# Two local-attention transformer stacks joined by layer-normalized full attention

A Trainium2 kernel in raw Bass, and a series of changes to it. Each change is traced through the code, then its result is given.

The kernel runs a two-layer stack of windowed attention and a gated feed-forward block twice over four sequences, with a full attention stage before the second stack. Each engine has its own program, in which 128-row tiles pass skewed stages from `LOAD` to `FFN_IN`, and a feed-forward burst runs once per eight tiles. `sp` issues the DMAs: it loads `x_att` and `h` from the DRAM buffer `stream`, moves parts of `v_own` and `x_mid`, and stores `x_new` into the next layer of `stream` in two halves per burst. Counting semaphores order the engines against each other. `s_st` counts the `zeros` store and the halves that `store` writes into `stream`, and `s_w` counts the constant loads.

## The inputs

The reference program's inputs, by name, type and shape:

~~~text
L0_attn_input_sequence: float32 [4, 1024, 128]
L0_attn_Wk: float32 [128, 128]
L0_attn_bk: float32 [128]
L0_attn_gk: float32 [128]
L0_attn_betak: float32 [128]
L0_attn_Wq: float32 [128, 128]
L0_attn_bq: float32 [128]
L0_attn_gq: float32 [128]
L0_attn_betaq: float32 [128]
L0_attn_Wv: float32 [128, 128]
L0_attn_bv: float32 [128]
L0_attn_gv: float32 [128]
L0_attn_betav: float32 [128]
L0_ffn_wqkv: float32 [2, 128, 1536]
L0_ffn_q_scale: float32 [2, 64]
L0_ffn_k_scale: float32 [2, 64]
L0_ffn_wo: float32 [2, 512, 128]
L0_ffn_ln_g: float32 [2, 128]
L0_ffn_ln_b: float32 [2, 128]
L0_ffn_w1: float32 [2, 128, 682]
L0_ffn_b1: float32 [2, 682]
L0_ffn_w2: float32 [2, 341, 128]
L0_ffn_b2: float32 [2, 128]
~~~

## The kernel

This version passes the check below. Parts that the changes do not touch are left out, as marked.

~~~python
from contextlib import ExitStack
import numpy as np
import concourse.bass as bass
from concourse import mybir
ALU = mybir.AluOpType
ACT = mybir.ActivationFunctionType
AX = mybir.AxisListType.X
F32 = mybir.dt.float32
BF16 = mybir.dt.bfloat16
P = 128
DIM = 128
HEADS = 8
DH = 64
WIN = 64
INNER = HEADS * DH
HID = DIM * 4 * 2 // 3
DEPTH = 2
SEQS = 4
SLEN = 1024
TILES = SLEN // P
ITERS = DEPTH * SEQS
NT = ITERS * TILES
PAIRS = HEADS // 2
CH = [(0, 128), (128, 128), (256, HID - 256)]
EPS = 1e-5
QK_SCALE = float(DH) ** 0.5
HALF = TILES // 2
LOAD, TH, QKV, TQK, ATT, WO, FFN_IN = 0, 1, 2, 3, 4, 5, 6
BURST = TILES + FFN_IN - 1
LAST = (ITERS - 1) * TILES + BURST
class Tile:
    def __init__(self, it, c, stack):
        self.it, self.c = it, c
        self.i = c % TILES
        self.first = stack * NT
    def count(self, back=0, every=1, unit=1):
        c = self.c - back + self.first
        k = (c // every + 1) * unit
        return k if self.it is None else self.it * (TILES // every * unit) + k
    def loads(self):
        k = self.c // TILES
        layer = (k if self.it is None else self.it + k) // SEQS
        return layer + (self.first // NT * DEPTH + 1)
def need(eng, sem, count):
    if not isinstance(count, int) or count > 0:
        eng.wait_ge(sem, count)
def pipeline(eng, step, stack):
    def tile_of(it, g):
        def f(skew):
            c = g - skew
            if it is None and not 0 <= c < NT:
                return None
            return Tile(it, c, stack)
        return f
    def burst_of(it, g):
        if (g - BURST) % TILES or (it is None and g < BURST):
            return None
        n = (g - BURST) // TILES + stack * ITERS
        return n if it is None else it + n
    for g in range(TILES):
        step(tile_of(None, g), burst_of(None, g))
    with eng.Fori(1, ITERS) as it:
        for j in range(TILES):
            step(tile_of(it, j), burst_of(it, j))
    for g in range(NT, LAST + 1):
        step(tile_of(None, g), burst_of(None, g))
def build(nc, x_in, w_attn, b_attn, kq_gain, v_gain, wqkv, qk_gain, wo_in, ln_gb, w1_in, b1_in, w2_in,
          b2_in, rope_in, mask_in, ident_in, out):
    stream = nc.dram_tensor("stream", [DEPTH + 1, SEQS, SLEN + 1, DIM], F32, kind="Internal").ap()
    mid = nc.dram_tensor("mid", [SEQS, SLEN, DIM], F32, kind="Internal").ap()
    with ExitStack() as ctx:
        def sb(name, shape, dt=F32):
            return ctx.enter_context(nc.sbuf_tensor(name, shape, dt))
        def ps(name, cols):
            return ctx.enter_context(nc.psum_tensor(name, [P, cols], F32))
        def sem(name):
            return ctx.enter_context(nc.semaphore(name))
        def sems(name, n):
            return [sem(f"{name}{k}") for k in range(n)]
# ... lines 80 to 82 left out
        mask_b = sb("mask_b", [P, 2, P], BF16)
        zeros = sb("zeros", [P, DIM])
        mhalf = sb("mhalf", [P, 24])
        epsilon = sb("epsilon", [P, 24])
        gain8 = sb("gain8", [P, HEADS])
        w_qkv = sb("w_qkv", [P, 3 * INNER])
        w_o = sb("w_o", [P, PAIRS, DIM])
        w_1raw = sb("w_1raw", [P, DEPTH, 2 * HID])
        w_1all = sb("w_1all", [P, DEPTH, 2 * HID])
        w_1 = sb("w_1", [P, 2 * HID])
        w_2 = sb("w_2", [P, 3, DIM])
        ln_gb_sb = sb("ln_gb_sb", [P, 2, DEPTH])
        b_1raw = sb("b_1raw", [P, DEPTH, 6])
        b_1all = sb("b_1all", [P, DEPTH, 6])
        b_1 = sb("b_1", [P, 6])
        b_2all = sb("b_2all", [P, DEPTH, DIM])
        b_2 = sb("b_2", [P, DIM])
        gains = sb("gains", [P, DEPTH, 2, 2, DH])
        rope_all = sb("rope_all", [P, DEPTH, TILES, 2, 2, DH])
        rope = sb("rope", [P, TILES, 2, 2, DH])
        w_kqv = sb("w_kqv", [P, 3, DIM])
# ... lines 104 to 155 left out
        QK = ps("QK", 1024)
        VB = ps("VB", 512)
        SC = ps("SC", 1024)
        TT = ps("TT", 1024)
        OB = ps("OB", 512)
        s_w = sem("s_w")
        s_zero = sem("s_zero")
        s_cast = sem("s_cast")
# ... lines 164 to 171 left out
        s_h = sems("s_h", 4)
        s_th = sem("s_th")
        s_hT = sem("s_hT")
        s_q = sem("s_q")
# ... lines 176 to 204 left out
        s_y = sem("s_y")
        s_xm = sem("s_xm")
        s_xb2 = sem("s_xb2")
        s_h2 = sems("s_h2", 4)
# ... lines 209 to 219 left out
        s_xn = sem("s_xn")
        s_st = sem("s_st")
        g_ld = sem("g_ld")
        g_x1 = sem("g_x1")
# ... lines 224 to 230 left out
        g_yT = sem("g_yT")
        g_pr = sem("g_pr")
        g_z = sem("g_z")
        g_zn = sem("g_zn")
        g_vg = sem("g_vg")
        g_tk = sem("g_tk")
        g_kT = sem("g_kT")
        g_s = sem("g_s")
        g_mx = sem("g_mx")
        g_nm = sem("g_nm")
        g_p = sem("g_p")
        g_tp = sem("g_tp")
        g_pTv = sem("g_pTv")
        g_pTa = sem("g_pTa")
        g_o = sem("g_o")
        g_rl = sem("g_rl")
        g_x2 = sem("g_x2")
        g_sto = sem("g_sto")
        block = ctx.enter_context(nc.Block())
        def banks(k):
            src = TT if k % 2 == 0 else QK
            return src[:, 0:512], src[:, 512:1024]
        def qk(ap):
            return ap.rearrange("p (t h d) -> p t h d", t=2, d=DH)
        def rows(ap):
            return ap.rearrange("(t p) c -> p t c", p=P)
        def stack_done(eng, stack):
            eng.wait_ge(s_st, (stack + 1) * ITERS * 32 + 16)
        @block.sync
        def _(sp):
            for dst, src in ((ident[:], ident_in), (mask_f[:], mask_in), (rope_all[:, 0], rope_in),
                             (rope_all[:, 1], rope_in), (w_1raw[:], w1_in.rearrange("l c n -> c l n")),
                             (w_kqv[:], w_attn), (kq_gb[:], kq_gain), (ln_gb_sb[:], ln_gb),
                             (b_kqv[:], b_attn.partition_broadcast(P)),
                             (v_gb[:], v_gain.partition_broadcast(P)),
                             (b_2all[:], b2_in.partition_broadcast(P)),
                             (gains[:, :, :, 0, :], qk_gain.partition_broadcast(P)),
                             (gains[:, :, :, 1, 0:32], qk_gain[:, :, 32:64].partition_broadcast(P)),
                             (gains[:, :, :, 1, 32:64], qk_gain[:, :, 0:32].partition_broadcast(P))):
                sp.dma_start(dst, src).then_inc(s_w, 16)
            sp.dma_start(b_1raw[:], b1_in).then_inc(s_w, 16)
            sp.wait_ge(s_zero, ZEROED)
            sp.dma_start(stream[:, :, 0, :].rearrange("l s c -> (l s) c"), zeros[0:(DEPTH + 1) * SEQS, :]).then_inc(s_st, 16)
            for s in range(SEQS):
                need(sp, g_y, s)
                sp.dma_start(x_att[:], rows(x_in[s])).then_inc(g_ld, 16)
                sp.wait_ge(g_y, s + 1)
                sp.dma_start(rows(stream[0, s, 1:, :]), x_new[:]).then_inc(g_sto, 16)
            sp.wait_ge(g_sto, 16 * SEQS)
            sp.wait_ge(s_w, N_CONST)
            sp.wait_ge(s_st, 16)
            sp.wait_ge(s_fold, 3)
            sp.wait_ge(s_b1, 1)
            def load_rope(l, i):
                sp.dma_start(rope[:, i], rope_all[:, l, i]).then_inc(s_rope[i], 16)
            def load_ffn(l):
                sp.dma_start(w_1[:], w_1all[:, l]).then_inc(s_ffnw, 16)
                sp.dma_start(b_1[:], b_1all[:, l]).then_inc(s_ffnw, 16)
                sp.dma_start(b_2[:], b_2all[:, l]).then_inc(s_ffnw, 16)
                for c, (at, n) in enumerate(CH):
                    sp.dma_start(w_2[0:n, c, :], w2_in[l, at:at + n, :]).then_inc(s_ffnw, 16)
            def load_qkv(l):
                sp.dma_start(w_qkv[:], wqkv[l]).then_inc(s_qkvw, 16)
            def load_wo(l):
                sp.dma_start(w_o[:], wo_in[l].rearrange("(c p) n -> p c n", p=P)).then_inc(s_wow, 16)
            def loads(t, l, s):
                i, k = t.i, t.i % 4
                base = P * i
                sp.dma_start(x_att[:, i, :], stream[l, s, base + 1:base + 1 + P, :]).then_inc(s_x[i], 16)
                sp.dma_start(h[:, k, 0:64], stream[l, s, base + 1:base + 1 + P, 0:64]).then_inc(s_h[k], 16)
                sp.dma_start(h[:, k, 64:128], stream[l, s, base:base + P, 64:128]).then_inc(s_h[k], 16)
            def moves(tile):
                if t := tile(QKV):
                    a, k = t.i % 2, t.i % 4
                    need(sp, s_vown, t.count())
                    sp.dma_start(v_prev[0:64, k, :], v_own[0:64, k, :]).then_inc(s_vlo[a], 16)
                    sp.dma_start(v_prev[64:128, (k + 1) % 4, :], v_own[64:128, k, :]).then_inc(s_vup[a], 16)
                if t := tile(WO):
                    i, k = t.i, t.i % 4
                    need(sp, s_xm, t.count())
                    sp.dma_start(h2[:, k, 0:64], x_mid[:, i, 0:64]).then_inc(s_h2[k], 16)
                    sp.dma_start(h2[1:128, k, 64:128], x_mid[0:127, i, 64:128]).then_inc(s_h2[k], 16)
                    before = x_mid[127:128, i - 1, 64:128] if i else zeros[0:1, 0:64]
                    sp.dma_start(h2[0:1, k, 64:128], before).then_inc(s_h2[k], 16)
            def store(l, s, n):
                for half in range(2):
                    need(sp, s_xn, n * 2 + (half + 1))
                    a, b = half * HALF, (half + 1) * HALF
                    sp.dma_start(rows(stream[l + 1, s, 1 + a * P:1 + b * P, :]), x_new[:, a:b, :]).then_inc(s_st, 16)
            def stack(k):
                first = k * ITERS
                def iteration(it, c, l, s, lb, sb_, at=(), after_burst=None):
                    for j in range(TILES):
                        def tile(skew):
                            n = j - skew + c
                            return Tile(it, n, k) if it is not None or 0 <= n < NT else None
                        if l is not None:
                            if not isinstance(l, int) or l > 0:
                                if j == 0:
                                    need(sp, s_st, (first - 1 + (c // TILES if it is None else it)) * 32 + 16)
                            loads(tile(0), l, s)
                        for when, do in at:
                            if when == j:
                                do()
                        moves(tile)
                        if j == BURST - TILES and lb is not None:
                            store(lb, sb_, (c // TILES if it is None else it) - 1 + first)
                            if after_burst:
                                after_burst()
                def wait_tile(s_, n, unit=1):
                    need(sp, s_, (n + k * NT + 1) * unit)
                load_qkv(0)
                for i in range(TILES):
                    load_rope(0, i)
                load_wo(0)
                load_ffn(0)
                iteration(None, 0, 0, 0, None, None)
                with sp.Fori(1, SEQS - 1) as it:
                    iteration(it, 0, 0, it, 0, it - 1)
                m = (SEQS - 1) * TILES
                def rope_after(i):
                    def do():
                        wait_tile(s_rot, m + i)
                        load_rope(1, i)
                    return do
                iteration(None, m, 0, SEQS - 1, 0, SEQS - 2,
                          [(i + 3, rope_after(i)) for i in range(TILES - 3)])
                def after_qkv():
                    wait_tile(s_v, m + TILES - 1)
                    load_qkv(1)
                def after_wo():
                    wait_tile(s_y, m + TILES - 1)
                    load_wo(1)
                iteration(None, m + TILES, 1, 0, 0, SEQS - 1,
                          [(0, rope_after(5)), (1, rope_after(6)), (2, after_qkv), (2, rope_after(7)), (5, after_wo)],
                          lambda: load_ffn(1))
                with sp.Fori(SEQS + 1, ITERS) as it:
                    iteration(it, 0, 1, it - SEQS, 1, it - SEQS - 1)
                for g in range(NT, LAST + 1):
                    moves(lambda skew: Tile(None, g - skew, k) if 0 <= g - skew < NT else None)
                store(1, SEQS - 1, first + ITERS - 1)
            stack(0)
            stack_done(sp, 0)
            with sp.Fori(0, SEQS) as s:
                need(sp, g_sto, (s * 2 + SEQS) * 16)
                sp.dma_start(x_att[:], rows(x_in[s])).then_inc(g_ld, 16)
                sp.dma_start(x_b2[:], rows(stream[DEPTH, s, 1:, :])).then_inc(g_ld, 16)
                need(sp, g_x2, (s + 1) * TILES)
                sp.dma_start(rows(mid[s]), x_2[:]).then_inc(g_sto, 16)
                need(sp, g_y, SEQS + (s + 1) * 2)
                sp.dma_start(rows(stream[0, s, 1:, :]), x_new[:]).then_inc(g_sto, 16)
            need(sp, g_sto, SEQS * 3 * 16)
            stack(1)
            stack_done(sp, 1)
            for s in range(SEQS):
                if s:
                    need(sp, g_x2, SEQS * TILES + s)
                sp.dma_start(x_att[:], rows(mid[s])).then_inc(g_ld, 16)
                sp.dma_start(x_b2[:], rows(stream[DEPTH, s, 1:, :])).then_inc(g_ld, 16)
                need(sp, g_x2, SEQS * TILES + s + 1)
                sp.dma_start(rows(out[s]), x_new[:]).then_inc(g_sto, 16)
                need(sp, g_sto, (SEQS * 3 + s + 1) * 16)
        @block.tensor
        def _(pe):
            mm = nc.tensor.matmul
            def transpose(dst, src):
                return nc.tensor.transpose(dst, src, ident[:])
            pe.wait_ge(s_w, N_CONST)
            pe.wait_ge(s_cast, 2)
            for l in range(DEPTH):
                for g in range(2):
                    for c, (at, n) in enumerate(CH):
# ... lines 403 to 406 left out
            pe.wait_ge(s_b1, 1)
            def step(stack):
                def f(tile, burst):
                    if t := tile(QKV):
# ... lines 411 to 437 left out
                    if t := tile(TH):
                        pe.wait_ge(s_h[t.i % 4], t.count(every=4, unit=32))
                        need(pe, s_vown, t.count(back=1))
                        need(pe, s_hT, t.count(back=1))
                        transpose(VB[:, 0:P], h[:, t.i % 4, :]).then_inc(s_th, 1)
                    if t := tile(FFN_IN):
                        pe.wait_ge(s_h2n, t.count())
                        if t2 := tile(QKV):
                            pe.wait_ge(s_vown, t2.count())
                        else:
                            pe.wait_ge(s_h2T, t.count(back=1))
                        transpose(VB[:, P:2 * P], h2n[:, t.i % 2, :]).then_inc(s_th2, 1)
                    if t := tile(ATT):
                        b = t.i % 2
                        pe.wait_ge(s_pTv, t.count())
                        pe.wait_ge(s_pTa, t.count())
                        need(pe, s_xm, t.count(back=1))
                        pe.wait_ge(s_vlo[b], t.count(every=2, unit=16))
                        if t.it is not None or t.c > 0:
                            pe.wait_ge(s_vup[1 - b], t.count(back=1, every=2, unit=16))
                        for w, v in ((0, v_prev), (1, v_own)):
# ... lines 459 to 476 left out
                    if t := tile(TQK):
                        i, b = t.i, t.i % 2
                        need(pe, s_p, t.count(back=1))
                        m = 1 if i == 0 else 0
                        for bank in range(2):
                            mm(SC[:, bank * 512:bank * 512 + 512], ident_b[:],
# ... lines 483 to 497 left out
                        last.then_inc(s_s, 1)
                    if burst is not None:
                        ffn(tile, burst)
                return f
            def ffn(tile, n):
# ... lines 503 to 510 left out
                def w1_pair(k):
                    half, c = divmod(k, 3)
                    at, m = CH[c]
                    a, g = banks(k)
                    if k >= 2:
                        pe.wait_ge(s_act2, n * 6 + (k - 1))
                    rhs = h2T[:, half * 512:half * 512 + 512]
                    mm(g[0:m], w_1[:, HID + at:HID + at + m], rhs, start=True, stop=True)
                    mm(a[0:m], w_1[:, at:at + m], rhs, start=True, stop=True).then_inc(s_w1, 1)
                def w2_half(half):
                    dst = VB if half == 0 else OB
                    pe.wait_ge(s_act2, n * 6 + (3 * half + 3))
                    if half == 0:
# ... lines 524 to 541 left out
            with pe.Fori(0, SEQS) as s:
# ... lines 543 to 559 left out
                for i in range(TILES + 1):
                    if i < TILES:
                        dst = QK if i % 2 else SC
                        if i >= 2:
                            pe.wait_ge(g_p, s * TILES + (i - 1))
# ... lines 565 to 568 left out
                    if i:
# ... lines 570 to 581 left out
                        if k == 0:
                            pe.wait_ge(g_vg, s * 2 + 2)
                        dst = OB if k % 2 else VB
                        src = pT2 if k % 2 else pT
                        for m in range(TILES):
                            last = mm(dst[:, 0:DIM], src[:, m, :], v_g[:, m, :], start=(m == 0), stop=(m == TILES - 1))
# ... lines 588 to 591 left out
        def _(dve):
            v = nc.vector
            v.memset(zeros[:], 0.0).then_inc(s_zero, 1)
            v.memset(v_prev[:], 0.0).then_inc(s_zero, 1)
            v.memset(kT[:], 0.0).then_inc(s_zero, 1)
# ... lines 597 to 599 left out
            v.memset(gain8[:], QK_SCALE).then_inc(s_zero, 1)
            dve.wait_ge(s_w, N_CONST)
            v.tensor_copy(ident_b[:], ident[:]).then_inc(s_cast, 1)
            v.tensor_copy(mask_b[:], mask_f[:]).then_inc(s_cast, 1)
            for l in range(DEPTH):
                v.tensor_tensor(rope_all[:, l].rearrange("p t a b d -> p t (a b d)"),
                                rope_all[:, l].rearrange("p t a b d -> p t (a b d)"),
# ... lines 607 to 609 left out
            dve.wait_ge(s_zero, ZEROED)
            for l in range(DEPTH):
                for c in range(6):
                    n = CH[c % 3][1]
# ... lines 614 to 616 left out
            def stats(src, n, slot0=0):
                for k in range(n):
                    last = v.bn_stats(st_g[:, slot0 + k, :], src(k))
                return last
            def stats_fence(n):
                dve.wait_ge(g_st, n * 2 - 1)
                v.tensor_copy(fence[:], zeros[:, 0:1]).then_inc(g_st, 1)
            def aggregate(n):
                for k in range(n):
                    last = v.bn_aggr(mv_g[:, k, :], st_g[:, k, :])
                return last
            def layer_norm(src, dst, n_st, n_rs):
                stats(lambda k: src[:, k, :], TILES).then_inc(g_st, 1)
                stats_fence(n_st)
                aggregate(TILES).then_inc(g_mv, 1)
                dve.wait_ge(g_rs, n_rs)
                for k in range(TILES):
                    last = v.tensor_scalar(dst[:, k, :], src[:, k, :], mv_g[:, k, 0:1], rs_g[:, k:k + 1],
                                           ALU.subtract, ALU.mult)
                return last
# ... lines 637 to 640 left out
            def step(tile, burst):
# ... lines 642 to 682 left out
                if t := tile(WO):
# ... lines 684 to 686 left out
                    need(dve, s_xb2, t.count(back=2))
                    v.tensor_tensor(x_mid[:, i, :], OB[:, 0:DIM], x_att[:, i, :], ALU.add).then_inc(s_xm, 1)
                if t := tile(ATT):
                    dve.wait_ge(s_tp, t.count())
# ... lines 691 to 694 left out
                    dve.wait_ge(s_sq, t.count())
                    need(dve, s_rn, t.count(back=2))
                    v.tensor_reduce(norm2[:, b, :], sq[:].rearrange("p (h d) -> p h d", d=DH), AX, ALU.add).then_inc(s_n2, 1)
                    dve.wait_ge(s_n2, t.count())
                    v.tensor_scalar(clip2[:, b, :], norm2[:, b, :], 1e-24, None, ALU.max).then_inc(s_cl, 1)
                if t := tile(ATT):
                    b = t.i % 2
                    v.reciprocal(rsums[:, b, :], psums[:, b, :]).then_inc(s_rsum, 1)
                    dve.wait_ge(s_rsum, t.count())
                    dve.wait_ge(s_o, t.count())
                    need(dve, s_to, t.count(back=1))
                    v.tensor_tensor(o_n[:].rearrange("q (h d) -> q h d", h=HEADS),
                                    OB[:, :].rearrange("q (h d) -> q h d", h=HEADS),
                                    rsums[:, b, :].unsqueeze(2).to_broadcast([P, HEADS, DH]), ALU.mult).then_inc(s_on, 1)
                if burst is not None:
                    n = burst
                    for k in range(6):
                        half, c = divmod(k, 3)
                        m = CH[c][1]
                        dve.wait_ge(s_gelu, n * 6 + (k + 1))
                        v.scalar_tensor_tensor(out=act2[0:m, half, c, :], in0=banks(k)[0][0:m], scalar=b_1[0:m, c:c + 1],
                                               in1=gelu[0:m, k % 2, :], op0=ALU.add, op1=ALU.mult).then_inc(s_act2, 1)
                        if k == 3 or k == 5:
                            half = k // 4
                            dve.wait_ge(s_w2, n * 2 + (half + 1))
                            if half == 0:
                                dve.wait_ge(s_xb2, tile(FFN_IN).count())
                                dve.wait_ge(s_st, n * 32 + 16)
                            src = (VB if half == 0 else OB)[:, :].rearrange("p (t c) -> p t c", t=HALF)
                            v.tensor_tensor(x_new[:, half * HALF:half * HALF + HALF, :], src,
                                            x_b2[:, half * HALF:half * HALF + HALF, :], ALU.add).then_inc(s_xn, 1)
            pipeline(dve, step, 0)
            stack_done(dve, 0)
            with dve.Fori(0, SEQS) as s:
                dve.wait_ge(g_ld, s * 32 + (SEQS * 16 + 32))
                dve.wait_ge(g_sto, (s * 2 + SEQS) * 16)
                v.scalar_tensor_tensor(out=x_mid[:].rearrange("p t c -> p (t c)"), in0=x_b2[:].rearrange("p t c -> p (t c)"),
                                       scalar=0.5, in1=x_att[:].rearrange("p t c -> p (t c)"),
                                       op0=ALU.mult, op1=ALU.add).then_inc(g_x1, 1)
                dve.wait_ge(g_x1, s + 1)
                layer_norm(x_mid, x_new, s * 3 + (SEQS + 1), s * 3 + (SEQS + 1)).then_inc(g_y, 1)
                z = act2[:].rearrange("p a b c -> p (a b c)").rearrange("p (i m) -> p i m", i=TILES)
                for i in range(TILES):
                    dve.wait_ge(g_pr, s * TILES + (i + 1))
                    v.tensor_tensor(z[:, i, :], QK[:, i % 2 * 512:i % 2 * 512 + 384], b_kqv[:], ALU.add).then_inc(g_z, 1)
                dve.wait_ge(g_z, s * TILES + TILES)
                stats(lambda k: z[:, k % 8, k // 8 * DIM:k // 8 * DIM + DIM], 24).then_inc(g_st, 1)
                stats_fence(s * 3 + (SEQS + 2))
                aggregate(24).then_inc(g_mv, 1)
                dve.wait_ge(g_rs, s * 3 + (SEQS + 2))
                for k in range(24):
                    zz = z[:, k % 8, k // 8 * DIM:k // 8 * DIM + DIM]
                    last = v.tensor_scalar(zz, zz, mv_g[:, k, 0:1], rs_g[:, k:k + 1], ALU.subtract, ALU.mult)
                last.then_inc(g_zn, 1)
                for i in range(TILES + 1):
                    if i < TILES:
                        b = i % 2
                        dve.wait_ge(g_s, s * TILES + (i + 1))
                        v.tensor_reduce(mx_g[:, b:b + 1], (QK if b else SC)[:, :], AX, ALU.max).then_inc(g_mx, 1)
                        dve.wait_ge(g_mx, s * TILES + (i + 1))
                        v.tensor_scalar(nm_g[:, b:b + 1], mx_g[:, b:b + 1], -1.0, None, ALU.mult).then_inc(g_nm, 1)
                    if i:
# ... lines 757 to 759 left out
                        if k >= 2:
                            dve.wait_ge(g_o, s * TILES + (k - 1))
                        v.tensor_copy((pT2 if b else pT)[:, 0:4, :],
                                      TT[:, 0:512].rearrange("k (h q) -> k h q", h=4)).then_inc(g_pTv, 1)
                        v.reciprocal(rl_g[:, b:b + 1], sm_g[:, b:b + 1]).then_inc(g_rl, 1)
                        dve.wait_ge(g_rl, s * TILES + (k + 1))
                        dve.wait_ge(g_o, s * TILES + (k + 1))
                        if k == 0:
                            dve.wait_ge(g_xy, s + 1)
                        v.scalar_tensor_tensor(out=x_2[:, k, :], in0=(OB if b else VB)[:, 0:DIM], scalar=rl_g[:, b:b + 1],
                                               in1=sq[:, k * DIM:k * DIM + DIM], op0=ALU.mult, op1=ALU.add).then_inc(g_x2, 1)
                dve.wait_ge(g_x2, s * TILES + TILES)
# ... lines 772 to 780 left out
        def _(act):
            def copy(dst, src):
                return nc.scalar.activation(dst, src, ACT.Copy)
            def step(tile, burst):
# ... lines 785 to 794 left out
                if t := tile(QKV):
                    b = t.i % 2
                    act.wait_ge(s_v, t.count())
                    need(act, s_o, t.count(back=3))
                    if t.it is not None or t.c >= 2:
                        act.wait_ge(s_vlo[b], t.count(back=2, every=2, unit=16))
                        act.wait_ge(s_vup[b], t.count(back=2, every=2, unit=16))
# ... lines 802 to 810 left out
                if t := tile(TH):
                    act.wait_ge(s_th, t.count())
                    if t2 := tile(FFN_IN):
                        act.wait_ge(s_th2, t2.count())
# ... lines 815 to 828 left out
                if t := tile(ATT):
                    act.wait_ge(s_to, t.count())
                    need(act, s_y, t.count(back=1))
                    copy(oT[:], OB[:].rearrange("d (c t) -> d c t", c=PAIRS)).then_inc(s_oT, 1)
                if burst is not None:
                    n = burst
                    for k in range(6):
# ... lines 836 to 845 left out
            with act.Fori(0, SEQS) as s:
# ... lines 847 to 852 left out
                for i in range(TILES + 1):
                    if i < TILES:
                        b = i % 2
                        act.wait_ge(g_nm, s * TILES + (i + 1))
                        if i >= 2:
                            act.wait_ge(g_tp, s * TILES + (i - 1))
                            act.wait_ge(g_rl, s * TILES + (i - 1))
                        nc.scalar.activation(probs[:, b].rearrange("p a b -> p (a b)"), (QK if b else SC)[:], ACT.Exp,
                                             bias=nm_g[:, b:b + 1], accum_out=sm_g[:, b:b + 1]).then_inc(g_p, 1)
                    if i:
# ... lines 863 to 865 left out
                        if k >= 2:
                            act.wait_ge(g_o, s * TILES + (k - 1))
                        copy((pT2 if b else pT)[:, 4:8, :],
                             TT[:, 512:1024].rearrange("k (h q) -> k h q", h=4)).then_inc(g_pTa, 1)
            pipeline(act, step, 1)
        @block.gpsimd
        def _(pool):
            g = nc.gpsimd
            pool.wait_ge(s_w, N_CONST)
            for l in range(DEPTH):
                last = g.tensor_scalar(w_1all[:, l, :], w_1raw[:, l, :], ln_gb_sb[:, 0, l:l + 1], None, ALU.mult)
            last.then_inc(s_fold, 1)
            pool.wait_ge(s_zero, ZEROED)
            def rstd(n, mv_count, ve_count):
                need(pool, g_mv, mv_count)
                g.tensor_tensor(ve_g[:, 0:n], mv_g[:, 0:n, 1], epsilon[:, 0:n], ALU.add).then_inc(g_ve, 1)
                pool.wait_ge(g_ve, ve_count)
                g.tensor_tensor(rs_g[:, 0:n], ve_g[:, 0:n], mhalf[:, 0:n], ALU.pow).then_inc(g_rs, 1)
            for s in range(SEQS):
                rstd(TILES, s + 1, s + 1)
            def step(tile, burst):
                if t := tile(FFN_IN):
                    i, b = t.i, t.i % 2
                    if i == 0:
                        pool.wait_ge(s_ffnw, t.loads() * 96)
                        k = t.count(back=TILES, every=TILES, unit=2)
                        need(pool, s_xn, k)
                    pool.wait_ge(s_xm, t.count())
                    g.tensor_tensor(x_b2[:, i, :], x_mid[:, i, :], b_2[:], ALU.add).then_inc(s_xb2, 1)
                    need(pool, s_mv2, t.count())
                    g.tensor_tensor(ve2[:, b, :], mv2[:, b, 1:2], epsilon[:, 0:1], ALU.add).then_inc(s_ve2, 1)
                    pool.wait_ge(s_ve2, t.count())
                    g.tensor_tensor(rstd2[:, b, :], ve2[:, b, :], mhalf[:, 0:1], ALU.pow).then_inc(s_rs2, 1)
                if t := tile(QKV):
                    b = t.i % 2
                    pool.wait_ge(s_rot, t.count())
                    need(pool, s_tqk, t.count(back=2))
                    g.tensor_tensor(q_r[:, b, :], rope_c[:, 0:512], rope_s[:, 0:512], ALU.add).then_inc(s_qr, 1)
                    need(pool, s_kr, t.count(back=1))
                    g.tensor_tensor(k_a[:], rope_c[:, 512:1024], rope_s[:, 512:1024], ALU.add).then_inc(s_ka, 1)
                    pool.wait_ge(s_cl, t.count())
                    g.tensor_tensor(rnorm[:, b, :], clip2[:, b, :], mhalf[:, 0:16], ALU.pow).then_inc(s_rn, 1)
                    pool.wait_ge(s_rn, t.count())
                    pool.wait_ge(s_ka, t.count())
                    g.tensor_tensor(k_r[:, b, :].rearrange("p (h d) -> p h d", h=HEADS),
                                    k_a[:].rearrange("p (h d) -> p h d", h=HEADS),
                                    rnorm[:, b, 8:16].unsqueeze(2).to_broadcast([P, HEADS, DH]), ALU.mult).then_inc(s_kr, 1)
                    need(pool, s_p, t.count(back=2))
                    g.tensor_tensor(qgain[:, b, :], rnorm[:, b, 0:8], gain8[:], ALU.mult).then_inc(s_qg, 1)
            pipeline(pool, step, 0)
            stack_done(pool, 0)
            with pool.Fori(0, SEQS) as s:
                rstd(TILES, s * 3 + (SEQS + 1), s * 3 + (SEQS + 1))
                pool.wait_ge(g_y, s * 2 + (SEQS + 1))
                g.tensor_tensor(sq[:], x_mid[:].rearrange("p t c -> p (t c)"), x_new[:].rearrange("p t c -> p (t c)"),
                                ALU.add).then_inc(g_xy, 1)
                rstd(24, s * 3 + (SEQS + 2), s * 3 + (SEQS + 2))
                pool.wait_ge(g_zn, s + 1)
                z = act2[:].rearrange("p a b c -> p (a b c)").rearrange("p (i m) -> p i m", i=TILES)
                vz = z[:, :, 2 * DIM:3 * DIM]
                g.tensor_tensor(x_b2[:], vz, v_gb[:, 0:1, :].to_broadcast([P, TILES, DIM]), ALU.mult).then_inc(g_vg, 1)
                pool.wait_ge(g_vg, s * 2 + 1)
                g.tensor_tensor(v_g[:], x_b2[:], v_gb[:, 1:2, :].to_broadcast([P, TILES, DIM]), ALU.add).then_inc(g_vg, 1)
                rstd(TILES, s * 3 + (SEQS + 3), s * 3 + (SEQS + 3))
            pipeline(pool, step, 1)
ZEROED = 7
N_CONST = 15 * 16
def tables():
    f = np.float32
    half_idx = np.arange(0, DH, 2, dtype=f)
    inv_freq = (f(1.0) / np.power(f(10000.0), half_idx / f(DH))).astype(f)
    t = np.arange(SLEN, dtype=f)
    ang = (t[:, None] * inv_freq[None, :]).astype(f)
    base = ((half_idx + f(0.4 * DH)) / f(1.4 * DH)).astype(f)
    power = ((t - f(SLEN // 2)) / f(WIN // 2)).astype(f)
    scale = np.power(base[None, :], power[:, None]).astype(f)
    cos, sin = np.cos(ang), np.sin(ang)
    rope = np.zeros((SLEN, 2, 2, DH), f)
    for m, sc in ((0, scale), (1, f(1.0) / scale)):
        rope[:, m, 0, :32] = rope[:, m, 0, 32:] = cos * sc
        rope[:, m, 1, :32] = -sin * sc
        rope[:, m, 1, 32:] = sin * sc
    rope = rope.reshape(TILES, P, 2, 2, DH).transpose(1, 0, 2, 3, 4)
    r = np.arange(WIN)[:, None]
    c = np.arange(WIN)[None, :]
    own, prev = (c <= r), (c >= r)
    allowed = np.zeros((2, P, P), bool)
    allowed[:, :64, :64] = own
    allowed[:, 64:, :64] = prev
    allowed[0, :64, 64:] = prev
    allowed[:, 64:, 64:] = own
    mask = np.where(allowed, 0.0, -1e30).astype(f).transpose(1, 0, 2)
    return (np.ascontiguousarray(rope), np.ascontiguousarray(mask), np.eye(P, dtype=f))
def kernel(**inputs):
# ... lines 960 to 962 left out
    A, L = "L0_attn_", "L0_ffn_"
    rope, mask, ident = tables()
    b1 = np.zeros((DEPTH, 2, 3 * P), a[L + "b1"].dtype)
    b1[:, :, :HID] = a[L + "b1"].reshape(DEPTH, 2, HID)
    b1 = b1.reshape(DEPTH, 6, P).transpose(2, 0, 1)
    arrays = {
        "x_in": a[A + "input_sequence"],
        "w_attn": np.stack([a[A + "Wk"], a[A + "Wq"], a[A + "Wv"]], axis=1),
        "b_attn": np.concatenate([a[A + "bk"], a[A + "bq"], a[A + "bv"]]),
        "kq_gain": np.stack([a[A + "gk"], a[A + "betak"], a[A + "gq"], a[A + "betaq"]], axis=1),
        "v_gain": np.stack([a[A + "gv"], a[A + "betav"]]),
        "wqkv": a[L + "wqkv"],
        "qk_gain": np.stack([a[L + "q_scale"], a[L + "k_scale"]], axis=1),
        "wo_in": a[L + "wo"],
        "ln_gb": np.stack([a[L + "ln_g"].T, a[L + "ln_b"].T], axis=1),
        "w1_in": a[L + "w1"], "b1_in": b1, "w2_in": a[L + "w2"], "b2_in": a[L + "b2"],
        "rope_in": rope, "mask_in": mask, "ident_in": ident,
# ... lines 980 to 982 left out
    args = [nc.dram_tensor(k, v.shape, mybir.dt.from_np(v.dtype), kind="ExternalInput").ap() for k, v in arrays.items()]
    out = nc.dram_tensor("out", [SEQS, SLEN, DIM], F32, kind="ExternalOutput").ap()
# ... lines 985 to 988 left out
~~~

## The check

Each version is built for the chip and then run in the instruction-level simulator with its race detector on. The run must end, and the outputs must be finite and agree with the reference within bounds. A version can fail by a data race (a PSUM bank conflict among them), a semaphore race, a deadlock, NaN or inf, wrong values, a read of memory that it has not written, or a refusal by the build. The simulator fills memory that was never written with NaN and refuses most reads of bytes that still belong to an earlier tile.

## Change 1, to the kernel above

~~~diff
--- before.py
+++ after.py
@@ -255,7 +255,7 @@
         def rows(ap):
             return ap.rearrange("(t p) c -> p t c", p=P)
         def stack_done(eng, stack):
-            eng.wait_ge(s_st, (stack + 1) * ITERS * 32 + 16)
+            eng.wait_ge(s_st, (stack + 1) * ITERS * 32)
         @block.sync
         def _(sp):
             for dst, src in ((ident[:], ident_in), (mask_f[:], mask_in), (rope_all[:, 0], rope_in),
~~~

The change lowers the `s_st` count that `stack_done` waits for by 16, for every engine that calls it. Two things are to be checked: whether both halves of the last `store` have landed in `stream[DEPTH, SEQS - 1]` before `sp` loads it into `x_b2`, and whether that `store` has finished reading `x_new` before `layer_norm` on `dve` writes it.

`sp` closes stack 0 with `store(1, SEQS - 1, first + ITERS - 1)`. The `zeros` store and seven earlier stores give 16 + 224 = 240, half 0 brings 256 and half 1 brings 272. `sp` loads `stream[DEPTH, 3]` in trip 3, behind a `g_sto` wait at 160 that takes in six later stores. Each spans 128 partitions and so all 16 DMA engines, and the Trainium skill, "DMA: Bandwidth & Descriptors", states that an engine's semaphore increment lands only after its earlier writes. Both halves have landed there.

`layer_norm` follows the `g_ld` wait of `dve` at 96, whose two newest loads were issued behind the store on the same 16 engines, so `x_new` has been read.

What decides is the wait itself. `stack_done(pool, 0)` now asks for 256. Half 0 meets it, and half 1, issued on `s_xn` at 16 with no order against that wait, raises the same semaphore and can meet it too. A second update that can meet a wait and has no order against it is a semaphore race, although the data at both places would be whole on a chip.

Verdict: it fails with a semaphore race.

Result: the version failed with a semaphore race.

~~~text
SemaphoreRace: SP (I-786) increments semaphore 182:s_st from 256 to 272 and is not ordered after Pool (I-8568)'s wait for it >= 256, which can be met by SP (I-784) (incremented it to 256) and also by this update: on hardware the wait may pass after either.
~~~

## Change 2, to the kernel above

~~~diff
--- before.py
+++ after.py
@@ -255,7 +255,7 @@
         def rows(ap):
             return ap.rearrange("(t p) c -> p t c", p=P)
         def stack_done(eng, stack):
-            eng.wait_ge(s_st, (stack + 1) * ITERS * 32 + 16)
+            eng.wait_ge(s_st, (stack + 1) * ITERS * 32)
         @block.sync
         def _(sp):
             for dst, src in ((ident[:], ident_in), (mask_f[:], mask_in), (rope_all[:, 0], rope_in),
@@ -270,7 +270,7 @@
                 sp.dma_start(dst, src).then_inc(s_w, 16)
             sp.dma_start(b_1raw[:], b1_in).then_inc(s_w, 16)
             sp.wait_ge(s_zero, ZEROED)
-            sp.dma_start(stream[:, :, 0, :].rearrange("l s c -> (l s) c"), zeros[0:(DEPTH + 1) * SEQS, :]).then_inc(s_st, 16)
+            sp.dma_start(stream[:, :, 0, :].rearrange("l s c -> (l s) c"), zeros[0:(DEPTH + 1) * SEQS, :]).then_inc(s_w, 16)
             for s in range(SEQS):
                 need(sp, g_y, s)
                 sp.dma_start(x_att[:], rows(x_in[s])).then_inc(g_ld, 16)
@@ -278,7 +278,6 @@
                 sp.dma_start(rows(stream[0, s, 1:, :]), x_new[:]).then_inc(g_sto, 16)
             sp.wait_ge(g_sto, 16 * SEQS)
             sp.wait_ge(s_w, N_CONST)
-            sp.wait_ge(s_st, 16)
             sp.wait_ge(s_fold, 3)
             sp.wait_ge(s_b1, 1)
             def load_rope(l, i):
@@ -327,7 +326,7 @@
                         if l is not None:
                             if not isinstance(l, int) or l > 0:
                                 if j == 0:
-                                    need(sp, s_st, (first - 1 + (c // TILES if it is None else it)) * 32 + 16)
+                                    need(sp, s_st, (first - 1 + (c // TILES if it is None else it)) * 32)
                             loads(tile(0), l, s)
                         for when, do in at:
                             if when == j:
@@ -719,7 +718,10 @@
                             dve.wait_ge(s_w2, n * 2 + (half + 1))
                             if half == 0:
                                 dve.wait_ge(s_xb2, tile(FFN_IN).count())
-                                dve.wait_ge(s_st, n * 32 + 16)
+                                if isinstance(n, int):
+                                    need(dve, s_st, n * 32)
+                                else:
+                                    dve.wait_ge(s_st, n * 32)
                             src = (VB if half == 0 else OB)[:, :].rearrange("p (t c) -> p t c", t=HALF)
                             v.tensor_tensor(x_new[:, half * HALF:half * HALF + HALF, :], src,
                                             x_b2[:, half * HALF:half * HALF + HALF, :], ALU.add).then_inc(s_xn, 1)
@@ -929,7 +931,7 @@
                 rstd(TILES, s * 3 + (SEQS + 3), s * 3 + (SEQS + 3))
             pipeline(pool, step, 1)
 ZEROED = 7
-N_CONST = 15 * 16
+N_CONST = 16 * 16
 def tables():
     f = np.float32
     half_idx = np.arange(0, DH, 2, dtype=f)
~~~

The change moves the increment of the `zeros` store into `stream` from `s_st` to `s_w`, raises `N_CONST` by 16, and takes 16 off the remaining `s_st` counts. Two things are to be checked: whether every `s_st` wait still covers the same `store` halves as before, and whether all `ZEROED` increments of `s_zero` come without any engine first passing `s_w` at `N_CONST`.

`s_st` is now raised only by the halves of `store`, 16 each, so store n takes it from `n * 32` to `n * 32 + 32`. `dve` asks for `n * 32` before burst n writes `x_new`, which is both halves of stores 0 to n - 1. Store n itself waits for the `s_xn` that this burst raises. `sp` asks for 96 before the first layer 1 loads, three whole stores, and `stack_done` asks for 256 and 512, eight and sixteen. For burst 0 the count is 0 and no `store` precedes it.

The `zeros` store is the sixteenth DMA on `s_w`, after fourteen in the loop and `b_1raw`, so 256 is reached. It is issued once `s_zero` stands at 7. The printed memsets that raise `s_zero`, from `zeros` to `gain8`, stand on `dve` above `dve.wait_ge(s_w, N_CONST)`. `sp` issues the store above its own `s_w` wait, and passing that wait means that row 0 of `stream` is filled before `loads` runs.

Verdict: it passes the check.

Result: the version passed the check.

## Change 3, to the kernel above

~~~diff
--- before.py
+++ after.py
@@ -278,7 +278,6 @@
                 sp.dma_start(rows(stream[0, s, 1:, :]), x_new[:]).then_inc(g_sto, 16)
             sp.wait_ge(g_sto, 16 * SEQS)
             sp.wait_ge(s_w, N_CONST)
-            sp.wait_ge(s_st, 16)
             sp.wait_ge(s_fold, 3)
             sp.wait_ge(s_b1, 1)
             def load_rope(l, i):
@@ -295,6 +294,9 @@
                 sp.dma_start(w_o[:], wo_in[l].rearrange("(c p) n -> p c n", p=P)).then_inc(s_wow, 16)
             def loads(t, l, s):
                 i, k = t.i, t.i % 4
+                x_att_read, h_read = t.count(back=TILES), t.count(back=4)
+                need(sp, s_th, h_read)
+                need(sp, s_xm, x_att_read)
                 base = P * i
                 sp.dma_start(x_att[:, i, :], stream[l, s, base + 1:base + 1 + P, :]).then_inc(s_x[i], 16)
                 sp.dma_start(h[:, k, 0:64], stream[l, s, base + 1:base + 1 + P, 0:64]).then_inc(s_h[k], 16)
~~~

The change removes the `s_st` wait before the first stack and makes `loads` wait on `s_th` and `s_xm` before it refills `h` and `x_att`. Two things are to be checked: whether the `zeros` store has landed in row 0 of `stream` before `loads` reads it into `h`, and whether the new counts are reached without work that `sp` issues later.

The `zeros` store writes 12 rows of `stream` and is issued ahead of the four stores into `stream[0, s]`. Those span 128 partitions, hence all 16 DMA engines, and `sp.wait_ge(g_sto, 16 * SEQS)` asks for all four. By the Trainium skill, "DMA: Bandwidth & Descriptors", an engine's increment lands only after every earlier write from that engine, so at 64 the 12 rows have landed. `loads` comes after this wait.

For tile c, `h_read` is c - 3 and `x_att_read` is c - 7. The first asks for the transpose of tile c - 4. That `TH` stage on `pe` waits for the `h` loads of tile c - 4 and for `s_vown` and `s_hT` of tile c - 5, so it needs no DMA of slot c or later. The second asks for the add of tile c - 8, and `moves` in the slot before has already waited on `s_xm` up to tile c - 6.

In stack 1 `first` is 64, so tile 0 asks for 61 and 57, which stack 0 has supplied. Integer counts of zero or less are skipped by `need`.

Verdict: it passes the check.

Result: the version passed the check.

## Change 4, to the kernel above

~~~diff
--- before.py
+++ after.py
@@ -719,7 +719,10 @@
                             dve.wait_ge(s_w2, n * 2 + (half + 1))
                             if half == 0:
                                 dve.wait_ge(s_xb2, tile(FFN_IN).count())
-                                dve.wait_ge(s_st, n * 32 + 16)
+                                if isinstance(n, int):
+                                    need(dve, s_st, n * 32)
+                                else:
+                                    dve.wait_ge(s_st, n * 32)
                             src = (VB if half == 0 else OB)[:, :].rearrange("p (t c) -> p t c", t=HALF)
                             v.tensor_tensor(x_new[:, half * HALF:half * HALF + HALF, :], src,
                                             x_b2[:, half * HALF:half * HALF + HALF, :], ALU.add).then_inc(s_xn, 1)
~~~

The change lowers by 16 the `s_st` count that `dve` awaits before a burst writes `x_new`, and skips the wait when that count is the integer zero. Two things are to be checked: whether `n * 32` implies that both halves of the previous `store` have read `x_new`, and whether bursts during layer 0 loads, where `sp` awaits no `s_st`, have that order.

With the 16 of the `zeros` store in `s_st`, stores 0 to n - 1 end at `n * 32 + 16`. A wait for `n * 32` can be met with one half of store n - 1 open, so the count alone does not cover both reads of `x_new`.

The rest of the order comes from the loads. `sp` issues store n - 1 in slot 5 of iteration n, then loads tiles 8n + 6 and 8n + 7 in slots 6 and 7. Store and loads span 128 partitions, hence all 16 DMA engines, and the Trainium skill, "DMA: Bandwidth & Descriptors", states that an engine's increment lands only after its earlier writes. `pe` waits on `s_h` for tile 8n + 7 in step 8n + 8, ahead of `w1_pair` in step 8n + 13, whose banks `dve` reads in burst n. Both halves are therefore complete, and `s_st` stands at `n * 32 + 16`, when `dve` gets to its wait, in layer 0 too. Burst 0 follows no `store`, and burst 8 stands behind `stack_done(dve, 0)` at 272.

Verdict: it passes the check.

Result: the version passed the check.

## Change 5, to the kernel above

~~~diff
--- before.py
+++ after.py
@@ -278,7 +278,6 @@
                 sp.dma_start(rows(stream[0, s, 1:, :]), x_new[:]).then_inc(g_sto, 16)
             sp.wait_ge(g_sto, 16 * SEQS)
             sp.wait_ge(s_w, N_CONST)
-            sp.wait_ge(s_st, 16)
             sp.wait_ge(s_fold, 3)
             sp.wait_ge(s_b1, 1)
             def load_rope(l, i):
~~~

The change removes the wait for `s_st` at 16 that `sp` makes before the first stack. Two things are to be checked: whether the `zeros` store has landed in row 0 of `stream` before `loads` reads that row into `h[:, k, 64:128]`, and whether the first later wait on `s_st` still tells the `zeros` store apart from the halves of `store`.

The `zeros` store covers 12 rows, row 0 of each `stream[l, s]`, and is issued ahead of the four prologue stores of `x_new`. `sp` keeps `sp.wait_ge(g_sto, 16 * SEQS)`, which asks for all four. Each takes 128 partitions and runs on all 16 DMA engines, while the 12 rows run on 12 of the same engines. The increment that an engine posts is a strongly ordered write, which lands only after every earlier write from that engine. At 64 the 12 rows are therefore in `stream`, before `loads` reads row 0 for tile 0.

The first later wait on `s_st` is that of `dve` in burst 0, at `n * 32 + 16` = 16. No half of `store` can count towards it, because `store` with n = 0 waits for `s_xn` at 1, which `dve` raises only after this wait. Burst 1 asks for 48, the `zeros` store and both halves of store 0. Before layer 1 `sp` asks for 112, the `zeros` store and six halves. Each count needs every increment issued so far, so no half can stand in for the `zeros` store.

Verdict: it passes the check.

Result: the version passed the check.

## Change 6, to the kernel above

~~~diff
--- before.py
+++ after.py
@@ -327,7 +327,7 @@
                         if l is not None:
                             if not isinstance(l, int) or l > 0:
                                 if j == 0:
-                                    need(sp, s_st, (first - 1 + (c // TILES if it is None else it)) * 32 + 16)
+                                    need(sp, s_st, (first - 1 + (c // TILES if it is None else it)) * 32)
                             loads(tile(0), l, s)
                         for when, do in at:
                             if when == j:
~~~

The change lowers by 16 the `s_st` count that `sp` awaits at the start of each iteration that loads layer 1. Two things are to be checked: whether the lower count is reachable only after both halves of the `store` into `stream[1, s]` have landed, and whether the `s_st` wait on `dve` alone keeps a burst from writing `x_new` before the previous `store` has read it.

Iteration `it` loads layer 1 of sequence `it - SEQS`, which store `it - 4` of the stack wrote. At `it` 4 in stack 0 the wait is now for 96. By then `sp` has issued the `zeros` store and stores 0, 1 and 2, 112 in all. Store 2 was issued on `s_xn` from burst 2, and `dve` let that burst write only at `s_st` 80, which is the `zeros` store and both halves of stores 0 and 1. So `stream[1, 0]` is whole before the wait is reached. The lower count alone leaves open one half of store 2, which no load reads before iteration 6. Later iterations keep this distance, and in stack 1 both sides grow by 256.

On `dve`, burst n still asks for `n * 32 + 16`, the `zeros` store and both halves of stores 0 to n - 1. Store n cannot add to it, since its first half waits for `s_xn` at `n * 2 + 1`, raised after this wait. Every earlier half has read `x_new` when the burst writes it.

Verdict: it passes the check.

Result: the version passed the check.
